# A change to a kernel

A Trainium2 kernel in raw Bass. Each change is traced through the code before it is run; then its result is given, and at the end why.

## The inputs

From the reference program:

~~~python
kernel_name = 'mk_audio_tower_d2_tok_audfeat256_r4_0c0dd4'
~~~

The reference program's inputs, by name, type and shape:

~~~text
x: float32 [64, 375, 16]
L0_tok_W: float32 [64, 256]
L0_tok_b: float32 [64]
L0_tok_gamma: float32 [64]
L0_tok_beta: float32 [64]
L0_attn_Wq: float32 [64, 64]
L0_attn_Wk: float32 [32, 64]
L0_attn_Wv: float32 [32, 64]
L0_attn_Wo: float32 [64, 64]
L0_ffn_gate_w: float32 [64, 8]
L0_ffn_gate_b: float32 [8]
L0_ffn_W1: float32 [8, 64, 128]
L0_ffn_b1: float32 [8, 128]
L0_ffn_W2: float32 [8, 128, 64]
L0_ffn_b2: float32 [8, 64]
L1_attn_x_mix: float32 [6, 64]
L1_attn_W_r: float32 [64, 64]
L1_attn_W_k: float32 [64, 64]
L1_attn_W_v: float32 [64, 64]
L1_attn_W_o: float32 [64, 64]
L1_attn_A_w: float32 [64, 64]
L1_attn_B_w: float32 [64, 64]
L1_attn_b_w: float32 [64]
L1_attn_A_a: float32 [64, 64]
L1_attn_B_a: float32 [64, 64]
L1_attn_b_a: float32 [64]
L1_attn_A_g: float32 [64, 128]
L1_attn_B_g: float32 [128, 64]
L1_attn_k_k: float32 [64]
L1_attn_k_a: float32 [64]
L1_attn_r_k: float32 [64]
L1_attn_gn_w: float32 [64]
L1_attn_gn_b: float32 [64]
L1_ffn_route_id: int32 [64]
L1_ffn_Wi: float32 [128, 64]
L1_ffn_bi: float32 [128]
L1_ffn_Wr: float32 [2, 16, 128, 128]
L1_ffn_br: float32 [2, 16, 128]
L1_ffn_Ws: float32 [2, 1, 128, 128]
L1_ffn_bs: float32 [2, 1, 128]
L1_ffn_Wo: float32 [64, 128]
L1_ffn_bo: float32 [64]
~~~

## The kernel

This version passes the check below. Parts that the changes do not touch are left out, as marked.

~~~python
import numpy as np
import concourse.bass as bass
from concourse import mybir
from contextlib import ExitStack
B, S_IN, F_IN = 64, 375, 16
PATCH, STRIDE, D = 16, 8, 64
T = (S_IN - PATCH) // STRIDE + 1
NH, NKV, HD = 8, 4, 8
E, HID = 8, 128
NR = 16
NL = 2
C = 4
PP = B // 2 // C
W = PP * T
LEVELS = (2, 4, 8, 16)
DECAY = -0.6065306597126334
SS_SCALE = 2.0 ** 20
NEG = -1.0e30
GROUPS = [
    [("tokA", 64), ("tokB", 64), ("mean", 128), ("vecs", 32)],
    [("wq", 128), ("wqr", 128), ("wk", 128), ("wkr", 128), ("wv", NKV * HD), ("cosq", T), ("sinq", T),
     ("cosk", T), ("sink", T), ("headmask", NH), ("identf", 128), ("identd", T), ("wo", 128)],
    [("gw", E), ("gb", E), ("tri", E * E), ("b1", E), ("w1", E * HID), ("w2", E * D), ("b2", 128)],
    [("Wr", 128), ("Wk", 128), ("Wvf", 128), ("Wvt", 64), ("Aw", 128), ("Bw", 128), ("Aa", 128), ("Ba", 128),
     ("Ag", 128), ("Bg", 64), ("Wo", 128), ("reset", W), ("mask4", 4 * T), ("maskL", T), ("negm1", T),
     ("negm1T", T), ("eye2", 2 * T), ("levels", len(LEVELS) * T), ("row32", 1)],
    [("Wi", 128), ("Ws", NL * 128), ("WoT", 64), ("Rb", NL * 128)],
]
COL, GROUP_OF, N_CONST = {}, {}, 0
GROUP_RANGE = []
# ... lines 31 to 37 left out
VECS = ["tok_b", "gamma", "beta", "b_w", "b_a", "k_k", "k_a", "r_k", "gn_w", "gn_b", "bi", "bo",
        "eps_ln", "eps_gn", "zero", "ten_ln2", "mix0", "mix1", "mix2", "mix3", "mix4", "mix5", "eidx", "shared",
        "cw_mid", "cw_low", "rb_mid", "rb_low"]
ARENA = 25 * W
H_, N_ = 0, W
def slot(i):
    return i * W
QBD_, KX_, VD_ = 5 * W, 8 * W, 16 * W
PB_ = VD_ + PP * 2 * NKV * 18
PT_ = PB_ + 512
XT_ = PT_ + 512
CH = T // 1 + 1
M4_, L_, TT_, X_, VT_, KR_ = slot(11), slot(9), slot(3), slot(10), slot(17), slot(1)
U_, Y_ = slot(1), slot(5)
WG1_ = slot(19)
CW_ = slot(13) + 160
SEMS = """rb_steps r_steps g_steps cst0 cst1 cst2 cst3 cst4 cst_bf ids psum0 init oneka rb_split
# ... lines 55 to 61 left out
kk bt0 bt tk kp kt kr1 krr bon0 bon_mm bon vt_mm vt
m_mm m_ev l_ev lv1 tt1 x_mm x_ev t_mm t_ev u_mm u_ev y_mm2 y_ev z_mm z_ev w_mm sa o_mm o_ev
gn_a gn_b2 gn_g ro_mm h3 f_mm f_relu r_mm r_relu fo_mm fo out_done""".split()
LNS = ["lt", "l1", "l2", "l3", "gn", "l4"]
SEMS += [f"x{c}" for c in range(C)] + [f"wg{l}_{c}" for l in range(NL) for c in range(C)]
def norm_steps(k):
    return [("mean", k, 0.6), ("var", k, 0.6)]
STEPS = [("tok", 0, 1.3)] + norm_steps(0) + norm_steps(1) + [("q", 0, 1.2), ("k", 0, 1.2), ("v", 0, 1.6)]
# ... lines 70 to 74 left out
STEPS += norm_steps(3) + [("rk", 0, 1.2), ("vw", 0, 1.2), ("aw", 0, 1.2), ("ab", 0, 0.6), ("gh", 0, 1.2), ("gg", 0, 0.6),
                          ("kk", 0, 0.6), ("vt", 0, 1.2), ("bon", 0, 0.6), ("m", 0, 2.5), ("m", 1, 2.5)]
# ... lines 77 to 80 left out
def schedule():
    keyed, at = [], 0.0
    for n, (name, i, us) in enumerate(STEPS):
        for c in range(C):
            keyed.append((at + SKEW[c], n, c, name, i))
        at += us
    return [(name, i, c) for _, _, c, name, i in sorted(keyed)]
SKEW = (0.0, 0.0, 0.0, 0.0)
ORDER = schedule()
COUNT = {}
for _name, _i, _c in ORDER:
    COUNT[_name, _i, _c] = 1 + sum(1 for key in COUNT if key[0] == _name)
def audio_tower(nc, xT, consts, masks_bf, route, wr, out):
    fp32, bf16, i32 = mybir.dt.float32, mybir.dt.bfloat16, mybir.dt.int32
    ALU, ACT, AX = mybir.AluOpType, mybir.ActivationFunctionType, mybir.AxisListType
    ctx = ExitStack()
    with ctx:
        def sb(name, shape, dt):
            return ctx.enter_context(nc.sbuf_tensor(name, shape, dt))
        sem = {n: ctx.enter_context(nc.semaphore(n)) for n in SEMS}
        K = sb("K", [128, N_CONST], fp32)
        KB = sb("KB", [128, 128 + T + E * 128], bf16)
# ... lines 103 to 105 left out
        rtmp = sb("rtmp", [1, 4, B], fp32)
# ... lines 107 to 113 left out
        WsI = sb("WsI", [128, NL * 128], fp32)
        PS = ctx.enter_context(nc.psum_tensor("PS", [128, 2 * C, 512], fp32))
        def k(name, lo=0, hi=None, p0=0, p1=128):
            o, w = COL[name]
            return K[p0:p1, o + lo:o + (w if hi is None else hi)]
        def vec(name):
            o = COL["vecs"][0] + VECS.index(name)
            return K[:, o:o + 1]
        def a(c, off, n=W, p0=0, p1=128):
            return arena[p0:p1, c, off:off + n]
        def pair(ap, t=T):
            return ap.rearrange("q (p t) -> q p t", t=t)
        def bank(c, b, n=W, lo=0, p0=0, p1=128):
            return PS[p0:p1, 2 * c + b, lo:lo + n]
        def both(c, n=W):
            return PS[:, 2 * c:2 * c + 2, 0:n]
        def over_pairs(ap, n=PP):
            return ap.unsqueeze(1).broadcast_to([ap.shape[0], n, ap.shape[1]])
        def half(c, off, j, lo, n, rows=T):
            return arena[64 * j:64 * j + rows, c, off + lo:off + lo + n]
        def halves(ap):
            return ap.rearrange("q (b w) -> q b w", b=2)
        def to_bank(c, b, n, j, i, rows):
            return PS[64 * j:64 * j + rows, 2 * c + b, n * i:n * i + n]
        def part_bf(c, i):
            return a(c, slot(i), W // 2).bitcast(bf16)
        identb, maskb, selb = KB[:, 0:128], KB[:, 128:128 + T], KB[:, 128 + T:]
        LN_EXP = "natural_log_exp_and_others"
        NORM_SLOTS = {p: (slot(2), slot(3)) for p in LNS}
        NORM_SLOTS["gn"] = (slot(10), slot(17))
        MW = 2 * T
        block = ctx.enter_context(nc.Block())
        @block.sync
        def _(sp):
            def load_consts(g):
                lo, hi = GROUP_RANGE[g]
                sp.dma_start(K[:, lo:hi], consts[:, lo:hi]).then_inc(sem[f"cst{g}"], 16)
            load_consts(0)
            for c in range(C):
                sp.dma_start(a(c, XT_, 2 * PP * CH), xT[:, c, :]).then_inc(sem[f"x{c}"], 16)
                if c == 0:
                    load_consts(1)
                    sp.dma_start(KB[:], masks_bf).then_inc(sem["cst_bf"], 16)
            sp.dma_start(rid[:], route[0:1, :]).then_inc(sem["ids"], 16)
            sp.dma_start(ridb[:], route[0:1, :].broadcast_to([3 * (NR + 1), B])).then_inc(sem["ids"], 16)
            for g in (2, 3, 4):
                load_consts(g)
            sp.wait_ge(sem["r_id"], 1)
            for l in range(NL):
                for c in range(C):
                    if l == 1:
                        sp.wait_ge(sem["h1"], c + 1)
                    for j in range(2):
                        for i in range(PP):
                            b = 32 * j + PP * c + i
                            e = sp.value_load(ride[0:1, b:b + 1], min_val=0, max_val=NR)
                            n = PP * j + i
                            dst = WG0[:, 2 * PP * c + n, :] if l == 0 else a(c, WG1_ + 128 * n, 128)
                            sp.dma_start(dst, wr[:, bass.ds(e * 128 + l * (NR + 1) * 128, 128)]).then_inc(
                                sem[f"wg{l}_{c}"], 16)
            for c in range(C):
                sp.wait_ge(sem["fo"], c + 1)
                sp.dma_start(out[:, c * W:(c + 1) * W], a(c, slot(6))).then_inc(sem["out_done"], 16)
            sp.wait_ge(sem["out_done"], 16 * C)
        @block.gpsimd
        def _(pool):
            g = nc.gpsimd
            for c in range(C):
                g.memset(a(c, QBD_, 3 * W), 0.0)
                g.memset(a(c, VD_, PP * 2 * NKV * 18 + 512), 0.0).then_inc(sem["init"], 1)
            pool.wait_ge(sem["cst4"], 16)
            pool.wait_ge(sem["cst1"], 16)
            for l in range(NL):
                g.tensor_tensor(WsI[:, 128 * l:128 * l + 128], k("Ws", 128 * l, 128 * l + 128), k("identf"),
                                ALU.add).then_inc(sem["wsI"], 1)
            for name, i, c in ORDER:
                n = COUNT[name, i, c]
                if name == "q":
                    pool.wait_ge(sem["q_mul"], n)
                    g.tensor_tensor(a(c, slot(2)), a(c, slot(2)), a(c, slot(3)), ALU.add).then_inc(sem["q_sum"], 1)
                elif name == "k":
                    pool.wait_ge(sem["k_mul"], n)
                    g.tensor_tensor(a(c, slot(4)), a(c, slot(4)), a(c, PT_), ALU.add).then_inc(sem["k_sum"], 1)
                    pool.wait_ge(sem["k_sum"], n)
                    g.tensor_tensor(
                        a(c, KX_, NH * W).rearrange("q (p h t) -> q p h t", h=NH, t=T),
                        pair(a(c, slot(4))).unsqueeze(2).broadcast_to([128, PP, NH, T]),
                        k("headmask").unsqueeze(1).unsqueeze(3).broadcast_to([128, PP, NH, T]),
                        ALU.mult).then_inc(sem["kx"], 1)
                elif name == "y":
                    pool.wait_ge(sem["y_mul"], n)
                    if i:
                        pool.wait_ge(sem["acc"], COUNT["y", i - 1, c])
                    g.tensor_tensor(a(c, H_), a(c, H_), a(c, slot(3 + i % 2)), ALU.add).then_inc(sem["acc"], 1)
                elif name == "kk":
                    pool.wait_ge(sem["kk"], n)
                    g.tensor_tensor(a(c, slot(5)), a(c, slot(3)), a(c, slot(15)), ALU.mult).then_inc(sem["bt0"], 1)
                    pool.wait_ge(sem["bt0"], n)
                    g.tensor_tensor(a(c, slot(5)), a(c, slot(5)), a(c, slot(14)), ALU.mult).then_inc(sem["bt"], 1)
                    pool.wait_ge(sem["kp"], n)
                    g.tensor_tensor(a(c, slot(7)), a(c, slot(10)), a(c, slot(14)), ALU.mult).then_inc(sem["kt"], 1)
                    kr = a(c, KR_, 2 * W).rearrange("q (p u t) -> q p u t", u=2, t=T)
                    g.tensor_tensor(kr[:, :, 1, :], pair(a(c, slot(9))), pair(a(c, slot(13))),
                                    ALU.mult).then_inc(sem["krr"], 1)
                elif name == "m" and i == 1:
                    pool.wait_ge(sem["l_ev"], n)
                    pool.wait_ge(sem["m_ev"], n)
                    tt = a(c, TT_, 2 * W).rearrange("q (p u t) -> q p u t", u=2, t=T)
                    m4 = a(c, M4_, 4 * W).rearrange("q (p u t) -> q p u t", u=4, t=T)
                    g.tensor_tensor(tt[:, :, 0, :], pair(a(c, L_)), over_pairs(k("negm1")), ALU.mult)
                    g.tensor_tensor(tt[:, :, 1, :], m4[:, :, 2, :], over_pairs(k("negm1T")),
                                    ALU.mult).then_inc(sem["lv1"], 1)
                    pool.wait_ge(sem["lv1"], c + 1)
                    tt2 = a(c, TT_, 2 * W).rearrange("q (p t) -> q p t", t=2 * T)
                    g.tensor_tensor(tt2, tt2, over_pairs(k("eye2")), ALU.add).then_inc(sem["tt1"], 1)
                elif name == "var" and LNS[i] == "gn":
                    pool.wait_ge(sem["gn_a"], c + 1)
                    g.tensor_tensor(a(c, slot(10)), a(c, slot(10)), a(c, slot(8)), ALU.add).then_inc(sem["gn_b2"], 1)
                    pool.wait_ge(sem["gn_b2"], c + 1)
                    g.tensor_tensor(a(c, slot(10)), a(c, slot(10)), a(c, slot(16)), ALU.mult).then_inc(sem["gn_g"], 1)
        @block.scalar
        def _(act):
            s = nc.scalar
            loaded = [None]
            def tables(name):
                if loaded[0] != name:
                    s.preload_act_table_set(name)
                    loaded[0] = name
            tables(LN_EXP)
            act.wait_ge(sem["cst0"], 16)
            for name, i, c in ORDER:
# ... lines 245 to 322 left out
                    s.copy(a(c, slot(16)), bank(c, 0)).then_inc(sem["gg"], 1)
                elif name == "kk":
# ... lines 325 to 331 left out
                    s.activation(a(c, slot(4)), a(c, slot(4)), ACT.Exp, scale=-0.5,
                                 bias=vec("ten_ln2")).then_inc(sem["kk_rs"], 1)
                elif name == "vt":
                    act.wait_ge(sem["vt_mm"], n)
                    s.copy(a(c, VT_, 512), bank(c, 0, 512)).then_inc(sem["vt"], 1)
                elif name == "u":
                    act.wait_ge(sem["u_mm"], n)
                    s.copy(a(c, U_, 512), bank(c, 0, 512)).then_inc(sem["u_ev"], 1)
                elif name == "y2":
                    act.wait_ge(sem["y_mm2"], n)
                    s.copy(a(c, Y_, 512), bank(c, 1, 512)).then_inc(sem["y_ev"], 1)
                elif name == "z":
                    act.wait_ge(sem["z_mm"], n)
                    s.activation(a(c, U_, 512), bank(c, 0, 512), ACT.Copy, scale=k("row32")).then_inc(sem["z_ev"], 1)
                elif name == "o":
                    act.wait_ge(sem["o_mm"], n)
                    s.copy(a(c, slot(9)), bank(c, 0)).then_inc(sem["o_ev"], 1)
                elif name == "f":
                    act.wait_ge(sem["f_mm"], n)
# ... lines 351 to 356 left out
        def _(dve):
# ... lines 358 to 382 left out
                v.scalar_tensor_tensor(out=rb, in0=hi, scalar=vec("rb_mid")[0:rows, :], in1=rb, op0=ALU.mult,
                                       op1=ALU.add).then_inc(sem["rb_steps"], 1)
# ... lines 385 to 387 left out
                v.scalar_tensor_tensor(out=out_, in0=hi, scalar=vec("rb_low")[0:rows, :], in1=rb, op0=ALU.mult,
                                       op1=ALU.add).then_inc(sem["rb_split"], 1)
            small = PP * E
            for name, i, c in ORDER:
# ... lines 392 to 508 left out
                    v.scalar_tensor_tensor(out=a(c, slot(5)), in0=part_bf(c, 10), scalar=vec("cw_mid"), in1=bank(c, 1),
                                           op0=ALU.mult, op1=ALU.add).then_inc(sem["c_r"], 1)
                    dve.wait_ge(sem["c_mid"], n)
                    v.scalar_tensor_tensor(out=part_bf(c, 12), in0=part_bf(c, 11), scalar=vec("cw_low"),
                                           in1=a(c, slot(5)), op0=ALU.mult, op1=ALU.add).then_inc(sem["cwT"], 1)
# ... lines 514 to 533 left out
                elif name == "kk":
# ... lines 535 to 539 left out
                                    ALU.add).then_inc(sem["tk"], 1)
                    dve.wait_ge(sem["tk"], n)
                    v.tensor_tensor(a(c, slot(10)), a(c, slot(10)), a(c, slot(12)), ALU.mult).then_inc(sem["kp"], 1)
                    dve.wait_ge(sem["kp"], n)
                    v.scalar_tensor_tensor(out=a(c, slot(8)), in0=a(c, slot(9)), scalar=vec("r_k"), in1=a(c, slot(10)),
                                           op0=ALU.mult, op1=ALU.mult).then_inc(sem["bon0"], 1)
                    dve.wait_ge(sem["kk_rs"], n)
                    v.tensor_tensor(a(c, slot(3)), a(c, slot(3)), a(c, slot(4)), ALU.mult).then_inc(sem["kk"], 1)
                    kr = a(c, KR_, 2 * W).rearrange("q (p u t) -> q p u t", u=2, t=T)
                    dve.wait_ge(sem["kk"], n)
                    v.tensor_tensor(kr[:, :, 0, 1:T], pair(a(c, slot(3)))[:, :, 1:T],
                                    pair(a(c, slot(13)))[:, :, 0:T - 1], ALU.mult)
                    v.tensor_copy(kr[:, :, 0, 0:1], pair(a(c, slot(3)))[:, :, 0:1]).then_inc(sem["kr1"], 1)
                elif name == "bon":
                    dve.wait_ge(sem["bon_mm"], n)
                    v.scalar_tensor_tensor(out=a(c, slot(8)), in0=bank(c, 1), scalar=float(D), in1=a(c, slot(11)),
                                           op0=ALU.mult, op1=ALU.mult).then_inc(sem["bon"], 1)
                elif name == "m":
                    dve.wait_ge(sem["m_mm"], n)
# ... lines 559 to 561 left out
                    v.tensor_tensor(m4, src[:, :, :, 0:4 * T],
                                    k("mask4").unsqueeze(1).unsqueeze(1).broadcast_to([128, 2, 2, 4 * T]),
                                    ALU.mult).then_inc(sem["m_ev"], 1)
                    v.tensor_tensor(lm, src[:, :, :, 4 * T:5 * T],
                                    k("maskL").unsqueeze(1).unsqueeze(1).broadcast_to([128, 2, 2, T]),
                                    ALU.mult).then_inc(sem["l_ev"], 1)
                elif name == "lx":
                    dve.wait_ge(sem["x_mm"], n)
                    v.tensor_tensor(pair(a(c, X_)), pair(bank(c, 0)), over_pairs(k("levels", i * T, i * T + T)),
                                    ALU.mult).then_inc(sem["x_ev"], 1)
                elif name == "lt":
                    dve.wait_ge(sem["t_mm"], n)
                    if i < len(LEVELS) - 1:
                        tt = halves(a(c, TT_, 2 * W))
                        v.tensor_tensor(tt, tt, both(c), ALU.subtract).then_inc(sem["t_ev"], 1)
                    else:
                        tt = a(c, TT_, 2 * W).rearrange("q (p u t) -> q p u t", u=2, t=T)[:, :, 1, :]
                        v.tensor_tensor(tt, tt, pair(bank(c, 1)), ALU.subtract).then_inc(sem["t_ev"], 1)
                elif name == "w":
                    dve.wait_ge(sem["w_mm"], n)
                    v.tensor_tensor(a(c, Y_, 512), a(c, Y_, 512), bank(c, 1, 512), ALU.subtract).then_inc(sem["sa"], 1)
                elif name == "ro":
                    dve.wait_ge(sem["ro_mm"], n)
                    v.tensor_tensor(a(c, H_), a(c, H_), bank(c, 0), ALU.add).then_inc(sem["h3"], 1)
                elif name == "fo":
                    dve.wait_ge(sem["fo_mm"], n)
# ... lines 588 to 590 left out
        def _(pe):
            def mm(o, l, r, start=True, stop=True):
                return nc.tensor.matmul(o, l, r, start=start, stop=stop)
            def m4(c, i, j, u, rows=T):
                return half(c, M4_, j, (4 * i + u) * T, T, rows)
            def tt(c, i, j, u):
                return half(c, TT_, j, (2 * i + u) * T, T)
# ... lines 598 to 600 left out
            for name, i, c in ORDER:
# ... lines 602 to 614 left out
                    mm(bank(c, 0), k("mean"), a(c, src)).then_inc(sem["ln_mean"], 1)
                elif name == "var":
                    pe.wait_ge(sem["ln_sq"], COUNT["mean", i, c])
                    mm(bank(c, 1), k("mean"), a(c, NORM_SLOTS[LNS[i]][1])).then_inc(sem["ln_var"], 1)
# ... lines 619 to 650 left out
                        last = nc.tensor.transpose(bank(c, 1, 128, 128 * g), a(c, PB_ + 128 * g, 128), k("identf"))
# ... lines 652 to 727 left out
                elif name == "kk":
                    pe.wait_ge(sem["kk_sq"], n)
                    mm(bank(c, 1), k("mean"), a(c, slot(4))).then_inc(sem["kk_mm"], 1)
                elif name == "vt":
                    pe.wait_ge(sem["gg"], n)
                    for p, j in pairs:
                        last = mm(to_bank(c, 0, D, j, p, T), half(c, slot(6), j, p * T, T, 64),
                                  k("Wvt", 0, D, 64 * j, 64 * j + 64))
                    last.then_inc(sem["vt_mm"], 1)
                elif name == "bon":
                    pe.wait_ge(sem["bon0"], n)
                    pe.wait_ge(sem["kk_cl"], n)
                    mm(bank(c, 1), k("mean"), a(c, slot(8))).then_inc(sem["bon_mm"], 1)
                elif name == "m":
                    if i == 0:
                        for ready in ("bt", "kt", "krr", "kr1", "bon", "vt"):
                            pe.wait_ge(sem[ready], c + 1)
                    else:
                        pe.wait_ge(sem["l_ev"], COUNT["m", 0, c])
                        pe.wait_ge(sem["m_ev"], COUNT["m", 0, c])
                    for q in range(PP // 2):
                        p = i * PP // 2 + q
                        for u in range(3):
                            for j in range(2):
                                lhs, rhs = [(7, KR_), (5, KR_), (None, slot(5))][u]
                                l = half(c, KR_, j, 2 * p * T, T, 64) if lhs is None else half(c, slot(lhs), j, p * T, T, 64)
                                w = MW if rhs == KR_ else T
                                col = (q % 2) * 5 * T + 2 * T * u
                                r = half(c, rhs, j, (2 if rhs == KR_ else 1) * p * T, w, 64)
                                last = mm(PS[64 * j:64 * j + T, 2 * c + q // 2, col:col + w], l, r)
                    last.then_inc(sem["m_mm"], 1)
                elif name == "lx":
                    if i == 0:
                        pe.wait_ge(sem["tt1"], c + 1)
                    else:
                        pe.wait_ge(sem["t_ev"], COUNT["lt", i - 1, c])
                    for p, j in pairs:
                        last = mm(to_bank(c, 0, T, j, p, T), m4(c, p, j, 2), tt(c, p, j, 0))
                    last.then_inc(sem["x_mm"], 1)
                elif name == "lt":
                    pe.wait_ge(sem["x_ev"], n)
                    for p in range(PP):
                        if i < len(LEVELS) - 1:
                            for j in range(2):
                                last = mm(PS[64 * j:64 * j + T, 2 * c + p // 4, (p % 4) * 2 * T:(p % 4) * 2 * T + T],
                                          tt(c, p, j, 1), half(c, X_, j, p * T, T))
                            for j in range(2):
                                last = mm(PS[64 * j:64 * j + T, 2 * c + p // 4, (p % 4) * 2 * T + T:(p % 4) * 2 * T + 2 * T],
                                          half(c, X_, j, p * T, T), tt(c, p, j, 1))
                        else:
                            for j in range(2):
                                last = mm(to_bank(c, 1, T, j, p, T), half(c, X_, j, p * T, T), tt(c, p, j, 1))
                    last.then_inc(sem["t_mm"], 1)
                elif name == "u":
                    pe.wait_ge(sem["t_ev"], COUNT["lt", len(LEVELS) - 1, c])
                    for p, j in pairs:
                        last = mm(to_bank(c, 0, D, j, p, T), m4(c, p, j, 0), half(c, VT_, j, p * D, D))
                    last.then_inc(sem["u_mm"], 1)
                elif name == "y2":
                    pe.wait_ge(sem["u_ev"], n)
                    for p, j in pairs:
                        last = mm(to_bank(c, 1, D, j, p, T), tt(c, p, j, 1), half(c, U_, j, p * D, D))
                    last.then_inc(sem["y_mm2"], 1)
                elif name == "z":
                    pe.wait_ge(sem["y_ev"], n)
                    for p, j in pairs:
                        last = mm(to_bank(c, 0, D, j, p, T), m4(c, p, j, 2, 32), half(c, Y_, j, p * D, D, 32))
                    last.then_inc(sem["z_mm"], 1)
                elif name == "w":
                    pe.wait_ge(sem["z_ev"], n)
                    for p, j in pairs:
                        last = mm(to_bank(c, 1, D, j, p, T), tt(c, p, j, 1), half(c, U_, j, p * D, D))
                    last.then_inc(sem["w_mm"], 1)
                elif name == "o":
                    pe.wait_ge(sem["sa"], n)
                    for p in range(PP):
                        for u in range(2):
                            for j in range(2):
                                last = mm(bank(c, 0, T, p * T, 64 * j, 64 * j + 64),
                                          half(c, (Y_, VT_)[u], j, p * D, D), m4(c, p, j, (3, 1)[u]), start=(u == 0),
                                          stop=(u == 1))
                    last.then_inc(sem["o_mm"], 1)
# ... lines 810 to 817 left out
                        pe.wait_ge(sem["wsI"], NL)
# ... lines 819 to 822 left out
                elif name == "r":
# ... lines 824 to 829 left out
                    for j in range(2):
# ... lines 831 to 837 left out
                        last = mm(bank(c, j), WsI[:, 128 * i:128 * i + 128], a(c, src + j * W), start=False)
# ... lines 839 to 844 left out
def shape_constants():
# ... lines 846 to 850 left out
    cos = np.tile(np.cos(emb).T, (2 * NH, 1)).astype(np.float32)
    sin = np.tile(np.sin(emb).T, (2 * NH, 1)).astype(np.float32)
    sign = np.tile(np.where(np.arange(HD) < HD // 2, -1.0, 1.0), 2 * NH)[:, None].astype(np.float32)
# ... lines 854 to 862 left out
    z["tri"] = np.tile((np.arange(E)[None, :] < np.arange(E)[:, None]).reshape(1, -1), (128, 1))
    z["reset"] = np.tile((np.arange(W) % T != 0)[None, :], (128, 1))
    z["mask4"] = np.concatenate([r < t, r <= t, r < t, -1.0 * (r <= t)], 1)
    z["maskL"] = r > t
# ... lines 867 to 869 left out
    z["levels"] = np.concatenate([(r // (2 * b) == t // (2 * b)) & (r // b > t // b) for b in LEVELS], 1)
# ... lines 871 to 879 left out
def kernel(**inputs):
# ... lines 881 to 886 left out
    def bd(m):
        o = np.zeros((128, 2 * m.shape[1]), np.float32)
        o[:64, :m.shape[1]] = m
        o[64:, m.shape[1]:] = m
        return o
    def dup(m):
        return np.concatenate([m, m], 0)
# ... lines 894 to 897 left out
    cst.update(
        tokA=wt[:, :128].T, tokB=wt[:, 128:].T, wq=bd(wq.T), wqr=bd(wq[rot].T), wk=bd(wk.T), wkr=bd(wk[rot].T),
        wv=dup(inp["L0_attn_Wv"].T), wo=bd(inp["L0_attn_Wo"].T), gw=dup(inp["L0_ffn_gate_w"]),
        gb=np.tile(inp["L0_ffn_gate_b"][None], (128, 1)), b1=inp["L0_ffn_b1"].T,
# ... lines 902 to 917 left out
    vecs = np.zeros((128, 32), np.float32)
# ... lines 919 to 936 left out
    cst["vecs"] = vecs
# ... lines 938 to 949 left out
    args = [nc.dram_tensor(n, v.shape, _mybir.dt.from_np(v.dtype), kind="ExternalInput").ap() for n, v in arrays.items()]
    args.append(nc.dram_tensor("out", (128, C * W), _mybir.dt.float32, kind="ExternalOutput").ap())
# ... lines 952 to 956 left out
~~~

## The check

Each version is built for the chip and then run in the instruction-level simulator with its race detector on. The run must end, and the outputs must be finite and agree with the reference within bounds. A version can fail by a data race, a semaphore race, a deadlock, NaN or inf, wrong values, a read of memory that it has not written, or a refusal by the build. The simulator fills memory that was never written with NaN and refuses most reads of bytes that still belong to an earlier tile.

## Change 1, to the kernel above

~~~diff
--- before.py
+++ after.py
@@ -17,13 +17,13 @@
 SS_SCALE = 2.0 ** 20
 NEG = -1.0e30
 GROUPS = [
-    [("tokA", 64), ("tokB", 64), ("mean", 128), ("vecs", 32)],
+    [("tokA", 64), ("tokB", 64), ("mean", 128), ("vecs", 36)],
     [("wq", 128), ("wqr", 128), ("wk", 128), ("wkr", 128), ("wv", NKV * HD), ("cosq", T), ("sinq", T),
      ("cosk", T), ("sink", T), ("headmask", NH), ("identf", 128), ("identd", T), ("wo", 128)],
     [("gw", E), ("gb", E), ("tri", E * E), ("b1", E), ("w1", E * HID), ("w2", E * D), ("b2", 128)],
     [("Wr", 128), ("Wk", 128), ("Wvf", 128), ("Wvt", 64), ("Aw", 128), ("Bw", 128), ("Aa", 128), ("Ba", 128),
      ("Ag", 128), ("Bg", 64), ("Wo", 128), ("reset", W), ("mask4", 4 * T), ("maskL", T), ("negm1", T),
-     ("negm1T", T), ("eye2", 2 * T), ("levels", len(LEVELS) * T), ("row32", 1)],
+     ("negm1T", T), ("eye2", 2 * T), ("levels", len(LEVELS) * 2 * T), ("row32", 1)],
     [("Wi", 128), ("Ws", NL * 128), ("WoT", 64), ("Rb", NL * 128)],
 ]
 COL, GROUP_OF, N_CONST = {}, {}, 0
@@ -37,8 +37,7 @@
     GROUP_RANGE.append((_start, N_CONST))
 VECS = ["tok_b", "gamma", "beta", "b_w", "b_a", "k_k", "k_a", "r_k", "gn_w", "gn_b", "bi", "bo",
         "eps_ln", "eps_gn", "zero", "ten_ln2", "mix0", "mix1", "mix2", "mix3", "mix4", "mix5", "eidx", "shared",
-        "cw_mid", "cw_low", "rb_mid", "rb_low"]
-ARENA = 25 * W
+        "cw_mid", "cw_low", "rb_mid", "rb_low", "feat0", "feat1", "tok0", "tok1", "early0", "early1"]
 H_, N_ = 0, W
 def slot(i):
     return i * W
@@ -47,9 +46,11 @@
 PT_ = PB_ + 512
 XT_ = PT_ + 512
 CH = T // 1 + 1
-M4_, L_, TT_, X_, VT_, KR_ = slot(11), slot(9), slot(3), slot(10), slot(17), slot(1)
-U_, Y_ = slot(1), slot(5)
-WG1_ = slot(19)
+M4_, L_, TT_, U_, Y_ = slot(11), slot(9), slot(3), slot(19), slot(3)
+KR_, X_, VT_, LT_, TB_, SA_ = ((slot(1), slot(17)), (slot(5), slot(7)), (slot(1), slot(17)), (slot(10), slot(15)),
+                               (slot(5), slot(7)), (slot(5), slot(19)))
+WG1_ = slot(19) + PP * D
+ARENA = WG1_ + 2 * PP * 128
 CW_ = slot(13) + 160
 SEMS = """rb_steps r_steps g_steps cst0 cst1 cst2 cst3 cst4 cst_bf ids psum0 init oneka rb_split
 r_id r_oh wsI
@@ -59,8 +60,8 @@
 gate_mm g_sub g_exp g_cmp cw cwT_mm c_hi c_r c_mid cwT b2_mm b2_add
 hid_mm gelu y_mm cwb y_mul acc
 delta xi rk_mm rk vw_mm vw aw_mm aw_aa aw_sg ab_mm ab g_hid g_sig gg_mm gg cs ep em kk0 kk_sq kk_mm kk_cl kk_ln kk_rs
-kk bt0 bt tk kp kt kr1 krr bon0 bon_mm bon vt_mm vt
-m_mm m_ev l_ev lv1 tt1 x_mm x_ev t_mm t_ev u_mm u_ev y_mm2 y_ev z_mm z_ev w_mm sa o_mm o_ev
+kk bt0 bt tk kp kt kr1 krr krb bon0 bon_mm bon vt_mm vt
+m_mm m_ev lv1 tt1 ltb ttb lt32 sab x_mm x_ev t_mm t_ev u_mm u_ev y_mm2 y_ev z_mm z_ev w_mm sa o_mm o_ev
 gn_a gn_b2 gn_g ro_mm h3 f_mm f_relu r_mm r_relu fo_mm fo out_done""".split()
 LNS = ["lt", "l1", "l2", "l3", "gn", "l4"]
 SEMS += [f"x{c}" for c in range(C)] + [f"wg{l}_{c}" for l in range(NL) for c in range(C)]
@@ -73,7 +74,8 @@
 for _i in range(E):
     STEPS += [("hid", _i, 1.2), ("y", _i, 0.8)]
 STEPS += norm_steps(3) + [("rk", 0, 1.2), ("vw", 0, 1.2), ("aw", 0, 1.2), ("ab", 0, 0.6), ("gh", 0, 1.2), ("gg", 0, 0.6),
-                          ("kk", 0, 0.6), ("vt", 0, 1.2), ("bon", 0, 0.6), ("m", 0, 2.5), ("m", 1, 2.5)]
+                          ("kk", 0, 0.6), ("bon", 0, 0.6), ("m", 0, 2.5), ("m", 1, 2.5),
+                          ("vt", 0, 1.2)]
 for _i in range(len(LEVELS)):
     STEPS += [("lx", _i, 1.3), ("lt", _i, 2.4)]
 STEPS += [("u", 0, 1.8), ("y2", 0, 1.8), ("z", 0, 1.8), ("w", 0, 1.8), ("o", 0, 2.6)] + norm_steps(4)
@@ -103,7 +105,6 @@
         arena = sb("arena", [128, C, ARENA], fp32)
         WG0 = sb("WG0", [128, B, 128], fp32)
         rid = sb("rid", [1, B], i32)
-        rtmp = sb("rtmp", [1, 4, B], fp32)
         ride = sb("ride", [1, B], i32)
         ridb = sb("ridb", [3 * (NR + 1), B], i32)
         oneh = sb("oneh", [3 * (NR + 1), B], bf16)
@@ -111,7 +112,6 @@
         smax = sb("smax", [128, C, NH], fp32)
         orec = sb("orec", [128, C, 2 * NH], fp32)
         oneka = sb("oneka", [128, 1], fp32)
-        WsI = sb("WsI", [128, NL * 128], fp32)
         PS = ctx.enter_context(nc.psum_tensor("PS", [128, 2 * C, 512], fp32))
         def k(name, lo=0, hi=None, p0=0, p1=128):
             o, w = COL[name]
@@ -135,13 +135,15 @@
             return ap.rearrange("q (b w) -> q b w", b=2)
         def to_bank(c, b, n, j, i, rows):
             return PS[64 * j:64 * j + rows, 2 * c + b, n * i:n * i + n]
+        def m2(c):
+            return a(c, M4_, 4 * W).rearrange("q (p u t) -> q p u t", u=4, t=T)[:, :, 2, :]
         def part_bf(c, i):
             return a(c, slot(i), W // 2).bitcast(bf16)
+        rtmp = a(0, ARENA - 4 * B, 4 * B, 0, 1).rearrange("q (r b) -> q r b", b=B)
         identb, maskb, selb = KB[:, 0:128], KB[:, 128:128 + T], KB[:, 128 + T:]
         LN_EXP = "natural_log_exp_and_others"
         NORM_SLOTS = {p: (slot(2), slot(3)) for p in LNS}
         NORM_SLOTS["gn"] = (slot(10), slot(17))
-        MW = 2 * T
         block = ctx.enter_context(nc.Block())
         @block.sync
         def _(sp):
@@ -184,8 +186,8 @@
             pool.wait_ge(sem["cst4"], 16)
             pool.wait_ge(sem["cst1"], 16)
             for l in range(NL):
-                g.tensor_tensor(WsI[:, 128 * l:128 * l + 128], k("Ws", 128 * l, 128 * l + 128), k("identf"),
-                                ALU.add).then_inc(sem["wsI"], 1)
+                ws = k("Ws", 128 * l, 128 * l + 128)
+                g.tensor_tensor(ws, ws, k("identf"), ALU.add).then_inc(sem["wsI"], 1)
             for name, i, c in ORDER:
                 n = COUNT[name, i, c]
                 if name == "q":
@@ -212,20 +214,18 @@
                     g.tensor_tensor(a(c, slot(5)), a(c, slot(5)), a(c, slot(14)), ALU.mult).then_inc(sem["bt"], 1)
                     pool.wait_ge(sem["kp"], n)
                     g.tensor_tensor(a(c, slot(7)), a(c, slot(10)), a(c, slot(14)), ALU.mult).then_inc(sem["kt"], 1)
-                    kr = a(c, KR_, 2 * W).rearrange("q (p u t) -> q p u t", u=2, t=T)
-                    g.tensor_tensor(kr[:, :, 1, :], pair(a(c, slot(9))), pair(a(c, slot(13))),
-                                    ALU.mult).then_inc(sem["krr"], 1)
-                elif name == "m" and i == 1:
-                    pool.wait_ge(sem["l_ev"], n)
+                    g.tensor_tensor(a(c, slot(12)), a(c, slot(9)), a(c, slot(13)), ALU.mult).then_inc(sem["krr"], 1)
+                elif name == "m":
                     pool.wait_ge(sem["m_ev"], n)
-                    tt = a(c, TT_, 2 * W).rearrange("q (p u t) -> q p u t", u=2, t=T)
-                    m4 = a(c, M4_, 4 * W).rearrange("q (p u t) -> q p u t", u=4, t=T)
-                    g.tensor_tensor(tt[:, :, 0, :], pair(a(c, L_)), over_pairs(k("negm1")), ALU.mult)
-                    g.tensor_tensor(tt[:, :, 1, :], m4[:, :, 2, :], over_pairs(k("negm1T")),
+                    p0, p1 = i * PP // 2, (i + 1) * PP // 2
+                    tt = a(c, TT_, 2 * W).rearrange("q (p u t) -> q p u t", u=2, t=T)[:, p0:p1]
+                    m4 = a(c, M4_, 4 * W).rearrange("q (p u t) -> q p u t", u=4, t=T)[:, p0:p1]
+                    g.tensor_tensor(tt[:, :, 0, :], pair(a(c, L_))[:, p0:p1], over_pairs(k("negm1"), PP // 2), ALU.mult)
+                    g.tensor_tensor(tt[:, :, 1, :], m4[:, :, 2, :], over_pairs(k("negm1T"), PP // 2),
                                     ALU.mult).then_inc(sem["lv1"], 1)
-                    pool.wait_ge(sem["lv1"], c + 1)
-                    tt2 = a(c, TT_, 2 * W).rearrange("q (p t) -> q p t", t=2 * T)
-                    g.tensor_tensor(tt2, tt2, over_pairs(k("eye2")), ALU.add).then_inc(sem["tt1"], 1)
+                    pool.wait_ge(sem["lv1"], n)
+                    tt2 = a(c, TT_ + 2 * p0 * T, W).rearrange("q (p t) -> q p t", t=2 * T)
+                    g.tensor_tensor(tt2, tt2, over_pairs(k("eye2"), PP // 2), ALU.add).then_inc(sem["tt1"], 1)
                 elif name == "var" and LNS[i] == "gn":
                     pool.wait_ge(sem["gn_a"], c + 1)
                     g.tensor_tensor(a(c, slot(10)), a(c, slot(10)), a(c, slot(8)), ALU.add).then_inc(sem["gn_b2"], 1)
@@ -331,18 +331,45 @@
                     act.wait_ge(sem["kk_ln"], n)
                     s.activation(a(c, slot(4)), a(c, slot(4)), ACT.Exp, scale=-0.5,
                                  bias=vec("ten_ln2")).then_inc(sem["kk_rs"], 1)
+                elif name == "bon":
+                    act.wait_ge(sem["krr"], n)
+                    for j in range(2):
+                        kr = a(c, KR_[j], 2 * W).rearrange("q (p u t) -> q p u t", u=2, t=T)
+                        last = s.activation(kr[:, :, 1, :], pair(a(c, slot(12))), ACT.Copy, scale=vec(f"feat{j}"))
+                    last.then_inc(sem["krb"], 1)
+                elif name == "m":
+                    act.wait_ge(sem["m_ev"], n)
+                    p0, p1 = i * PP // 2, (i + 1) * PP // 2
+                    for j in range(2):
+                        last = s.activation(pair(a(c, LT_[j]))[:, p0:p1], m2(c)[:, p0:p1], ACT.Copy, scale=vec(f"tok{j}"))
+                    last.then_inc(sem["ltb"], 1)
                 elif name == "vt":
                     act.wait_ge(sem["vt_mm"], n)
-                    s.copy(a(c, VT_, 512), bank(c, 0, 512)).then_inc(sem["vt"], 1)
+                    for j in range(2):
+                        last = s.activation(a(c, VT_[j], 512), bank(c, 0, 512), ACT.Copy, scale=vec(f"tok{j}"))
+                    last.then_inc(sem["vt"], 1)
+                elif name == "lt" and i == len(LEVELS) - 1:
+                    act.wait_ge(sem["t_ev"], n)
+                    for j in range(2):
+                        last = s.activation(pair(a(c, TB_[j])), a(c, TT_, 2 * W).rearrange(
+                            "q (p u t) -> q p u t", u=2, t=T)[:, :, 1, :], ACT.Copy, scale=vec(f"tok{j}"))
+                    last.then_inc(sem["ttb"], 1)
+                    for j in range(2):
+                        last = s.activation(pair(a(c, LT_[j])), m2(c), ACT.Copy, scale=vec(f"early{j}"))
+                    last.then_inc(sem["lt32"], 1)
                 elif name == "u":
                     act.wait_ge(sem["u_mm"], n)
                     s.copy(a(c, U_, 512), bank(c, 0, 512)).then_inc(sem["u_ev"], 1)
                 elif name == "y2":
+                    act.wait_ge(sem["ttb"], n)
                     act.wait_ge(sem["y_mm2"], n)
                     s.copy(a(c, Y_, 512), bank(c, 1, 512)).then_inc(sem["y_ev"], 1)
                 elif name == "z":
                     act.wait_ge(sem["z_mm"], n)
                     s.activation(a(c, U_, 512), bank(c, 0, 512), ACT.Copy, scale=k("row32")).then_inc(sem["z_ev"], 1)
+                elif name == "w":
+                    act.wait_ge(sem["sa"], n)
+                    s.activation(a(c, SA_[0], 512), a(c, Y_, 512), ACT.Copy, scale=vec("tok0")).then_inc(sem["sab"], 1)
                 elif name == "o":
                     act.wait_ge(sem["o_mm"], n)
                     s.copy(a(c, slot(9)), bank(c, 0)).then_inc(sem["o_ev"], 1)
@@ -545,11 +572,15 @@
                                            op0=ALU.mult, op1=ALU.mult).then_inc(sem["bon0"], 1)
                     dve.wait_ge(sem["kk_rs"], n)
                     v.tensor_tensor(a(c, slot(3)), a(c, slot(3)), a(c, slot(4)), ALU.mult).then_inc(sem["kk"], 1)
-                    kr = a(c, KR_, 2 * W).rearrange("q (p u t) -> q p u t", u=2, t=T)
                     dve.wait_ge(sem["kk"], n)
-                    v.tensor_tensor(kr[:, :, 0, 1:T], pair(a(c, slot(3)))[:, :, 1:T],
-                                    pair(a(c, slot(13)))[:, :, 0:T - 1], ALU.mult)
-                    v.tensor_copy(kr[:, :, 0, 0:1], pair(a(c, slot(3)))[:, :, 0:1]).then_inc(sem["kr1"], 1)
+                    for j in range(2):
+                        kr = a(c, KR_[j], 2 * W).rearrange("q (p u t) -> q p u t", u=2, t=T)
+                        v.scalar_tensor_tensor(out=kr[:, :, 0, 1:T], in0=pair(a(c, slot(3)))[:, :, 1:T],
+                                               scalar=vec(f"feat{j}"), in1=pair(a(c, slot(13)))[:, :, 0:T - 1],
+                                               op0=ALU.mult, op1=ALU.mult)
+                        last = v.tensor_scalar(kr[:, :, 0, 0:1], pair(a(c, slot(3)))[:, :, 0:1], vec(f"feat{j}"), None,
+                                               ALU.mult)
+                    last.then_inc(sem["kr1"], 1)
                 elif name == "bon":
                     dve.wait_ge(sem["bon_mm"], n)
                     v.scalar_tensor_tensor(out=a(c, slot(8)), in0=bank(c, 1), scalar=float(D), in1=a(c, slot(11)),
@@ -561,14 +592,17 @@
                     lm = a(c, L_ + i * (W // 2), W // 2).rearrange("q (b i u) -> q b i u", b=2, u=T)
                     v.tensor_tensor(m4, src[:, :, :, 0:4 * T],
                                     k("mask4").unsqueeze(1).unsqueeze(1).broadcast_to([128, 2, 2, 4 * T]),
-                                    ALU.mult).then_inc(sem["m_ev"], 1)
+                                    ALU.mult)
                     v.tensor_tensor(lm, src[:, :, :, 4 * T:5 * T],
                                     k("maskL").unsqueeze(1).unsqueeze(1).broadcast_to([128, 2, 2, T]),
-                                    ALU.mult).then_inc(sem["l_ev"], 1)
+                                    ALU.mult).then_inc(sem["m_ev"], 1)
                 elif name == "lx":
                     dve.wait_ge(sem["x_mm"], n)
-                    v.tensor_tensor(pair(a(c, X_)), pair(bank(c, 0)), over_pairs(k("levels", i * T, i * T + T)),
-                                    ALU.mult).then_inc(sem["x_ev"], 1)
+                    x = a(c, X_[0], 2 * (X_[1] - X_[0])).rearrange("q (j w) -> q j w", j=2)[:, :, 0:W]
+                    level = k("levels", 2 * i * T, 2 * (i + 1) * T).rearrange("q (j t) -> q j t", j=2)
+                    v.tensor_tensor(x.rearrange("q j (p t) -> q j p t", t=T),
+                                    pair(bank(c, 0)).unsqueeze(1).broadcast_to([128, 2, PP, T]),
+                                    level.unsqueeze(2).broadcast_to([128, 2, PP, T]), ALU.mult).then_inc(sem["x_ev"], 1)
                 elif name == "lt":
                     dve.wait_ge(sem["t_mm"], n)
                     if i < len(LEVELS) - 1:
@@ -580,6 +614,8 @@
                 elif name == "w":
                     dve.wait_ge(sem["w_mm"], n)
                     v.tensor_tensor(a(c, Y_, 512), a(c, Y_, 512), bank(c, 1, 512), ALU.subtract).then_inc(sem["sa"], 1)
+                    dve.wait_ge(sem["sa"], n)
+                    v.tensor_scalar(a(c, SA_[1], 512), a(c, Y_, 512), vec("tok1"), None, ALU.mult).then_inc(sem["sab"], 1)
                 elif name == "ro":
                     dve.wait_ge(sem["ro_mm"], n)
                     v.tensor_tensor(a(c, H_), a(c, H_), bank(c, 0), ALU.add).then_inc(sem["h3"], 1)
@@ -591,10 +627,10 @@
         def _(pe):
             def mm(o, l, r, start=True, stop=True):
                 return nc.tensor.matmul(o, l, r, start=start, stop=stop)
-            def m4(c, i, j, u, rows=T):
-                return half(c, M4_, j, (4 * i + u) * T, T, rows)
-            def tt(c, i, j, u):
-                return half(c, TT_, j, (2 * i + u) * T, T)
+            def m4(c, p, u):
+                return a(c, M4_ + (4 * p + u) * T, T)
+            def tt(c, p, u):
+                return a(c, TT_ + (2 * p + u) * T, T)
             pairs = [(i, j) for i in range(PP) for j in range(2)]
             pe.wait_ge(sem["psum0"], 1)
             pe.wait_ge(sem["cst0"], 16)
@@ -728,83 +764,86 @@
                 elif name == "kk":
                     pe.wait_ge(sem["kk_sq"], n)
                     mm(bank(c, 1), k("mean"), a(c, slot(4))).then_inc(sem["kk_mm"], 1)
-                elif name == "vt":
-                    pe.wait_ge(sem["gg"], n)
-                    for p, j in pairs:
-                        last = mm(to_bank(c, 0, D, j, p, T), half(c, slot(6), j, p * T, T, 64),
-                                  k("Wvt", 0, D, 64 * j, 64 * j + 64))
-                    last.then_inc(sem["vt_mm"], 1)
                 elif name == "bon":
                     pe.wait_ge(sem["bon0"], n)
                     pe.wait_ge(sem["kk_cl"], n)
                     mm(bank(c, 1), k("mean"), a(c, slot(8))).then_inc(sem["bon_mm"], 1)
                 elif name == "m":
                     if i == 0:
-                        for ready in ("bt", "kt", "krr", "kr1", "bon", "vt"):
-                            pe.wait_ge(sem[ready], c + 1)
+                        for ready in ("bt", "kt", "krb", "kr1", "bon"):
+                            pe.wait_ge(sem[ready], COUNT["kk", 0, c])
                     else:
-                        pe.wait_ge(sem["l_ev"], COUNT["m", 0, c])
                         pe.wait_ge(sem["m_ev"], COUNT["m", 0, c])
                     for q in range(PP // 2):
                         p = i * PP // 2 + q
+                        kt, bt = a(c, slot(7) + p * T, T), a(c, slot(5) + p * T, T)
                         for u in range(3):
                             for j in range(2):
-                                lhs, rhs = [(7, KR_), (5, KR_), (None, slot(5))][u]
-                                l = half(c, KR_, j, 2 * p * T, T, 64) if lhs is None else half(c, slot(lhs), j, p * T, T, 64)
-                                w = MW if rhs == KR_ else T
+                                kr = KR_[j] + 2 * p * T
+                                l, r = [(kt, a(c, kr, 2 * T)), (bt, a(c, kr, 2 * T)), (a(c, kr, T), bt)][u]
                                 col = (q % 2) * 5 * T + 2 * T * u
-                                r = half(c, rhs, j, (2 if rhs == KR_ else 1) * p * T, w, 64)
-                                last = mm(PS[64 * j:64 * j + T, 2 * c + q // 2, col:col + w], l, r)
+                                last = mm(PS[64 * j:64 * j + T, 2 * c + q // 2, col:col + (1 if u == 2 else 2) * T], l, r)
                     last.then_inc(sem["m_mm"], 1)
+                elif name == "vt":
+                    pe.wait_ge(sem["m_ev"], COUNT["m", 1, c])
+                    for p, j in pairs:
+                        last = mm(to_bank(c, 0, D, j, p, T), half(c, slot(6), j, p * T, T, 64),
+                                  k("Wvt", 0, D, 64 * j, 64 * j + 64))
+                    last.then_inc(sem["vt_mm"], 1)
                 elif name == "lx":
                     if i == 0:
-                        pe.wait_ge(sem["tt1"], c + 1)
+                        pe.wait_ge(sem["tt1"], COUNT["m", 1, c])
+                        pe.wait_ge(sem["ltb"], COUNT["m", 1, c])
+                        pe.wait_ge(sem["vt"], COUNT["vt", 0, c])
                     else:
                         pe.wait_ge(sem["t_ev"], COUNT["lt", i - 1, c])
                     for p, j in pairs:
-                        last = mm(to_bank(c, 0, T, j, p, T), m4(c, p, j, 2), tt(c, p, j, 0))
+                        last = mm(to_bank(c, 0, T, j, p, T), a(c, LT_[j] + p * T, T), tt(c, p, 0))
                     last.then_inc(sem["x_mm"], 1)
                 elif name == "lt":
                     pe.wait_ge(sem["x_ev"], n)
                     for p in range(PP):
                         if i < len(LEVELS) - 1:
+                            lo = (p % 4) * 2 * T
                             for j in range(2):
-                                last = mm(PS[64 * j:64 * j + T, 2 * c + p // 4, (p % 4) * 2 * T:(p % 4) * 2 * T + T],
-                                          tt(c, p, j, 1), half(c, X_, j, p * T, T))
+                                last = mm(PS[64 * j:64 * j + T, 2 * c + p // 4, lo:lo + T], tt(c, p, 1),
+                                          a(c, X_[j] + p * T, T))
                             for j in range(2):
-                                last = mm(PS[64 * j:64 * j + T, 2 * c + p // 4, (p % 4) * 2 * T + T:(p % 4) * 2 * T + 2 * T],
-                                          half(c, X_, j, p * T, T), tt(c, p, j, 1))
+                                last = mm(PS[64 * j:64 * j + T, 2 * c + p // 4, lo + T:lo + 2 * T],
+                                          a(c, X_[j] + p * T, T), tt(c, p, 1))
                         else:
                             for j in range(2):
-                                last = mm(to_bank(c, 1, T, j, p, T), half(c, X_, j, p * T, T), tt(c, p, j, 1))
+                                last = mm(to_bank(c, 1, T, j, p, T), a(c, X_[j] + p * T, T), tt(c, p, 1))
                     last.then_inc(sem["t_mm"], 1)
                 elif name == "u":
                     pe.wait_ge(sem["t_ev"], COUNT["lt", len(LEVELS) - 1, c])
                     for p, j in pairs:
-                        last = mm(to_bank(c, 0, D, j, p, T), m4(c, p, j, 0), half(c, VT_, j, p * D, D))
+                        last = mm(to_bank(c, 0, D, j, p, T), m4(c, p, 0), a(c, VT_[j] + p * D, D))
                     last.then_inc(sem["u_mm"], 1)
                 elif name == "y2":
+                    pe.wait_ge(sem["ttb"], n)
                     pe.wait_ge(sem["u_ev"], n)
                     for p, j in pairs:
-                        last = mm(to_bank(c, 1, D, j, p, T), tt(c, p, j, 1), half(c, U_, j, p * D, D))
+                        last = mm(to_bank(c, 1, D, j, p, T), a(c, TB_[j] + p * T, T), a(c, U_ + p * D, D))
                     last.then_inc(sem["y_mm2"], 1)
                 elif name == "z":
+                    pe.wait_ge(sem["lt32"], n)
                     pe.wait_ge(sem["y_ev"], n)
                     for p, j in pairs:
-                        last = mm(to_bank(c, 0, D, j, p, T), m4(c, p, j, 2, 32), half(c, Y_, j, p * D, D, 32))
+                        last = mm(to_bank(c, 0, D, j, p, T), a(c, LT_[j] + p * T, T), a(c, Y_ + p * D, D))
                     last.then_inc(sem["z_mm"], 1)
                 elif name == "w":
                     pe.wait_ge(sem["z_ev"], n)
                     for p, j in pairs:
-                        last = mm(to_bank(c, 1, D, j, p, T), tt(c, p, j, 1), half(c, U_, j, p * D, D))
+                        last = mm(to_bank(c, 1, D, j, p, T), a(c, TB_[j] + p * T, T), a(c, U_ + p * D, D))
                     last.then_inc(sem["w_mm"], 1)
                 elif name == "o":
-                    pe.wait_ge(sem["sa"], n)
+                    pe.wait_ge(sem["sab"], 2 * n)
                     for p in range(PP):
                         for u in range(2):
                             for j in range(2):
                                 last = mm(bank(c, 0, T, p * T, 64 * j, 64 * j + 64),
-                                          half(c, (Y_, VT_)[u], j, p * D, D), m4(c, p, j, (3, 1)[u]), start=(u == 0),
+                                          a(c, (SA_, VT_)[u][j] + p * D, D), m4(c, p, (3, 1)[u]), start=(u == 0),
                                           stop=(u == 1))
                     last.then_inc(sem["o_mm"], 1)
                 elif name == "ro":
@@ -835,7 +874,7 @@
                             b = PP * j + p
                             w = WG0[:, 2 * PP * c + b, :] if i == 0 else a(c, WG1_ + 128 * b, 128)
                             mm(bank(c, j, T, p * T), w, a(c, src + j * W + p * T, T), start=False, stop=False)
-                        last = mm(bank(c, j), WsI[:, 128 * i:128 * i + 128], a(c, src + j * W), start=False)
+                        last = mm(bank(c, j), k("Ws", 128 * i, 128 * i + 128), a(c, src + j * W), start=False)
                     last.then_inc(sem["r_mm"], 1)
                 elif name == "fo":
                     pe.wait_ge(sem["r_relu"], COUNT["r", 1, c])
@@ -863,11 +902,12 @@
     z["tri"] = np.tile((np.arange(E)[None, :] < np.arange(E)[:, None]).reshape(1, -1), (128, 1))
     z["reset"] = np.tile((np.arange(W) % T != 0)[None, :], (128, 1))
     z["mask4"] = np.concatenate([r < t, r <= t, r < t, -1.0 * (r <= t)], 1)
-    z["maskL"] = r > t
+    z["maskL"] = (r > t) & (r < T)
     z["negm1"] = -1.0 * ((r // 2 == t // 2) & (r > t))
     z["negm1T"] = -1.0 * ((r // 2 == t // 2) & (r < t))
     z["eye2"] = np.concatenate([r == t, r == t], 1)
-    z["levels"] = np.concatenate([(r // (2 * b) == t // (2 * b)) & (r // b > t // b) for b in LEVELS], 1)
+    z["levels"] = np.concatenate([(r // (2 * b) == t // (2 * b)) & (r // b > t // b) & (r < T) & (q[:, None] // 64 == j)
+                                  for b in LEVELS for j in range(2)], 1)
     z["row32"] = r >= 32
     out = {n: np.asarray(x, np.float32) for n, x in z.items()}
     causal = np.where((r < T) & (t > r), NEG, 0.0)
@@ -915,7 +955,7 @@
         rb[at:at + NR] = inp["L1_ffn_br"].transpose(1, 0, 2).reshape(NR, -1)
         rb[at + NR] = inp["L1_ffn_bs"][:, 0].reshape(-1)
     cst["b2"], cst["Rb"] = b2, rb
-    vecs = np.zeros((128, 32), np.float32)
+    vecs = np.zeros((128, 36), np.float32)
     cols = dict(tok_b=inp["L0_tok_b"], gamma=inp["L0_tok_gamma"], beta=inp["L0_tok_beta"], b_w=inp["L1_attn_b_w"],
                 b_a=inp["L1_attn_b_a"], k_k=inp["L1_attn_k_k"], k_a=inp["L1_attn_k_a"], r_k=inp["L1_attn_r_k"],
                 gn_w=inp["L1_attn_gn_w"], gn_b=inp["L1_attn_gn_b"], bo=inp["L1_ffn_bo"])
@@ -934,6 +974,9 @@
     vecs[:, VECS.index("cw_low")] = -1.0 * (row % 64 // E >= 2)
     vecs[:, VECS.index("rb_mid")] = -1.0 * (row // (NR + 1) >= 1)
     vecs[:, VECS.index("rb_low")] = -1.0 * (row // (NR + 1) >= 2)
+    for j in range(2):
+        for n, rows in (("feat", D), ("tok", T), ("early", 32)):
+            vecs[64 * j:64 * j + rows, VECS.index(f"{n}{j}")] = 1
     cst["vecs"] = vecs
     packed = np.zeros((128, N_CONST), np.float32)
     for n, (o, w) in COL.items():
~~~

### Trace

1. Hunks in order.
 - GROUPS/VECS: `vecs` 32 to 36, `levels` doubled, six mask vectors.
 - Layout: KR_, X_, VT_, LT_, TB_, SA_ become pairs; U_, Y_, WG1_ and ARENA move.
 - SEMS: `l_ev` leaves; krb, ltb, ttb, lt32, sab arrive.
 - STEPS: `vt` moves behind `m`.
 - Buffers: rtmp becomes a slice of arena; WsI becomes `Ws` in place; `m2` helper added, MW removed.
 - Pool: krr goes to slot 12; `m` runs per half.
 - ScalarE: new bon, m, lt and w branches; vt is doubled and y2 also waits ttb.
 - VectorE: KR pairs, one m_ev per half, doubled X, second SA half in `w`.
 - PE: all scan matmuls contract 128 rows.
 - Host: maskL, levels, vecs.

2. Sizes. T=45, PP=8, W=360, D=64. ARENA = 6840+512+2048 = 9400. K = 292+1033+1752+2406+704 = 6187 columns, 24748 B. KB is 2394, arena 150400, WG0 32768, rid/ride/ridb/oneh 896, smax/orec/oneka 388. The sum is 211594 B against about 208 KiB, leaving about 1,200 B. One allocation (line 110) is left out, so the total cannot be finished. Nothing printed exceeds it.

3. Map, in columns. KR 360-1080 and 6120-6840; X and TB 1800-2160 and 2520-2880; VT 360-872 and 6120-6632; LT 3600-3960 and 5400-5760; TT 1080-1800; Y 1080-1592; U 6840-7352; SA 1800-2312 and 6840-7352; WG1 7352-9400; rtmp 9144-9400, chunk 0. XT ends at 7936+736 = 8672, below rtmp. WG1 of chunk 0 reaches rtmp, but its DMA waits `r_id` and `h1`. The rtmp accesses are in left-out lines. U ends exactly where WG1 begins.

4. Does KR arrive complete? VectorE writes u=0 for both j and increments `kr1` on its last instruction. ScalarE waits `krr`, writes u=1 for both j, then increments `krb`. The Trainium skill gives both engines strict FIFO queues. PE waits bt, kt, krb, kr1, bon at c+1. Pool overwrites slot 12 only after `kp`, which read it. Closed by the `for ready in` line.

5. Do the 128-row contractions give the half product? KR_j is zero outside 64j..64j+63, so kt and bt rows of the other half multiply zero. All 64 feature rows are real data. u=2 keeps KR as the left operand and bt as the right, width T, as before.

6. Do stale PSUM rows 45-63 enter? mask4 uses r<t or r<=t, false for r>=45 as t<=44. maskL now has `& (r < T)`; negm1 is true at r=45, t=44, but L is zero there. `levels` also has r<T. TT after `both(c)` holds stale values in rows 45-63, but LT_j and X_j are zero there and TB is masked by tok. Those rows must be finite; PE waits `psum0` first, whose writer is left out. VT, SA and LT are masked too. The `q` in `q[:, None] // 64` is defined in left-out lines.

7. Counts in `m`: for c=0, m0 has n=1 and m1 has n=5. m_ev, lv1, tt1, ltb each rise once per half and chunk, and `lx` waits COUNT["m",1,c]=5..8. m_ev sits on the second VectorE write, so the FIFO covers M4. Pool half i=1 covers TT_+360..+720, four pairs of 90. LT slots 10 and 15 were last read by Pool for kt and bt0, both ahead of m_mm.

8. `vt` waits m_ev of m1, so bank 0 is free and the KR reads precede it on PE. VT overwrites KR after vt_mm. Slot 6 is untouched by the printed writes between. `lx` i=0 waits `vt`, so bank 0 is read before x is written.

9. X access: 1440 columns from 1800, split j=2 by 720, first 360 of each: 1800-2160 and 2520-2880. Levels give [128,2,8,45] with three free dimensions; one PSUM input. Legal, and PE finished with bt/kt before x_mm.

10. TB and LT after the last level: ScalarE waits t_ev n, so PE has finished reading X and LT. PE waits ttb in y2 and lt32 in z. Mask `early` is 32 rows, matching the old 32-row contraction. Y overwrites TT, whose TB copy is covered by the ttb wait. U is rewritten after z_mm, behind y2 on PE. Banks alternate 0,1,0,1 with u_ev, y_ev, z_ev in between.

11. `w`: VectorE does `subtract ... then_inc(sem["sa"], 1)`, waits sa n, then writes SA_[1] and increments `sab`. ScalarE waits sa n, writes SA_[0] and increments the same `sab`. SA_[1] lies on U and SA_[0] on TB_[0]; both are free after w_mm.

12. PE `o` waits `sem["sab"], 2 * n`. With SKEW all zero, ORDER runs w for c=0..3, then o for c=0..3. Waits are 2, 4, 6, 8. Must the value 2 mean one increment from each engine for chunk 0? VectorE after w(0) goes to w(1), needing only w_mm>=2 and its own sa>=2. PE has w(1) ahead of o(0), so w_mm reaches 2 with no regard to ScalarE's w(0). No VectorE line waits for ScalarE's half. If ScalarE has not finished w(0), two VectorE increments, chunks 0 and 1, make sab=2. PE then passes and reads SA_[0] of chunk 0 at 1800-2312 unwritten by ScalarE. The same holds at 4 and 6; only 8 is unambiguous.

13. Could another wait order this? PE's earlier waits here are u_ev, z_ev, y_ev, ttb, lt32, all before ScalarE's w write. `sa` is VectorE's and does not report ScalarE. o(0) has only the sab wait. Not closed. Natural timing tends to hide it: o(0) comes after all four w groups, leaving ScalarE time. The values may well be right in one run, but the wait can be met by different increments.

14. Remaining places. o accumulates u=0 then u=1 per quadrant pair, start on the first; bank 0 was freed by z_ev. gn writes slots 10 and 17 after o_mm. Ws in place is elementwise with equal addresses, and PE waits wsI>=NL. No printed fault there.

15. Weighing: masks, overlays and counts hold. The standing fault is `sab`, shared by two unordered engines and waited at partial totals. With the race detector on, the forecast is a semaphore race at the first `o` waits; the unprotected SA_[0] read is its consequence. The remaining chance of passing is that the detector credits only the observed increments.

Verdict before the run: it fails with a semaphore race (chance of passing: 23 in 100).

### Result

The version failed with a semaphore race.

~~~text
SemaphoreRace: PE (I-6391) waits for semaphore $213 sab >= 2, which can be met by DVE (I-3693) (incremented it to 1), Activation (I-2810) (incremented it to 2) and also by DVE (I-3693) (incremented it to 1), Activation (I-2810) (incremented it to 2), Activation (I-2812) (incremented it to 4): on hardware the wait may pass after either.
~~~

## Trying a fix

Trace step 12 found this fault: the PE wait `sab >= 2` can be met by DVE and Activation increments in different mixes. A repair can make each count name one engine's half; `sa`, raised only by VectorE, can carry SA_[1] without another semaphore.

~~~diff
--- before.py
+++ after.py
@@ -369,5 +369,5 @@
                     s.activation(a(c, U_, 512), bank(c, 0, 512), ACT.Copy, scale=k("row32")).then_inc(sem["z_ev"], 1)
                 elif name == "w":
-                    act.wait_ge(sem["sa"], n)
+                    act.wait_ge(sem["sa"], 2 * n - 1)
                     s.activation(a(c, SA_[0], 512), a(c, Y_, 512), ACT.Copy, scale=vec("tok0")).then_inc(sem["sab"], 1)
                 elif name == "o":
@@ -615,6 +615,6 @@
                     dve.wait_ge(sem["w_mm"], n)
                     v.tensor_tensor(a(c, Y_, 512), a(c, Y_, 512), bank(c, 1, 512), ALU.subtract).then_inc(sem["sa"], 1)
-                    dve.wait_ge(sem["sa"], n)
-                    v.tensor_scalar(a(c, SA_[1], 512), a(c, Y_, 512), vec("tok1"), None, ALU.mult).then_inc(sem["sab"], 1)
+                    dve.wait_ge(sem["sa"], 2 * n - 1)
+                    v.tensor_scalar(a(c, SA_[1], 512), a(c, Y_, 512), vec("tok1"), None, ALU.mult).then_inc(sem["sa"], 1)
                 elif name == "ro":
                     dve.wait_ge(sem["ro_mm"], n)
@@ -839,5 +839,6 @@
                     last.then_inc(sem["w_mm"], 1)
                 elif name == "o":
-                    pe.wait_ge(sem["sab"], 2 * n)
+                    pe.wait_ge(sem["sa"], 2 * n)
+                    pe.wait_ge(sem["sab"], n)
                     for p in range(PP):
                         for u in range(2):
~~~

VectorE alone raises `sa`, to 2n-1 after the subtract and 2n after SA_[1]; ScalarE alone raises `sab`, to n. Each PE wait then has one ordered set of increments, and both halves are covered. No semaphore or space is added. The risks are an unprinted use of `sa` and a second fault among the overlays or left-out lines that this race hid; the traced overlays hold, so a pass is likely. Chance of passing: 82 in 100.

The patched version passed the check.

The pass confirms that the `sab` report is gone and that no second fault showed in the simulator; the patched version was not run on a chip. It cures the fault: `sa` is raised by VectorE alone, `sab` by ScalarE alone, and PE waits for both halves. The two masked copies can still overlap, and no part of the change is given up, at the cost of one more PE wait per chunk in `o`. The printed lines show no other place to mend.

## Why change 1 failed

The deciding rule is the message's own: a wait must not be one that different sets of increments can meet. Before the change PE waited in `o` for `sa` at `n`, which the printed lines raise on VectorE alone, once per chunk and in order, so each value meant one chunk. A chip could be harmed too: by the code, a lagging ScalarE would let PE read `SA_[0]` before it is written (not run).

The trace in hindsight. The forecast was right, and step 12 decided it. Its example takes both increments from VectorE, for chunks 0 and 1; the message prints another alternative, with a second Activation increment. The cause is the same shared counter, and the code supports the example. Step 13's "Natural timing tends to hide it" was a guess about timing, consistent with Activation taking the count to 2 in the run. The result settles step 15's doubt whether the detector credits only observed increments: it does not. Steps 2, 3 and 6 leaned on left-out lines (one allocation, the rtmp accesses, the `psum0` writer and `q`); the pass of the patched version showed no fault there.

To carry over. When a change splits one producer across two engines that increment the same semaphore, check every wait below the final total: if a later trip's increment is ordered neither after the wait nor after all the increments that the wait counts, give each engine its own count and wait for both.
